# A change to a kernel

A Trainium2 kernel in raw Bass. Each change is traced through the code before it is run; then its result is given, and at the end why.

## The inputs

From the reference program:

~~~python
kernel_name = 'mk_gnn_preln_d2_gnn_r8_2edf58'
~~~

The reference program's inputs, by name, type and shape:

~~~text
x: float32 [12500, 32]
src: int32 [400000]
dst: int32 [400000]
edge_attr_3: float32 [400000, 3]
edge_weight: float32 [400000]
L0_gnn_Wq: float32 [32, 32]
L0_gnn_Wk: float32 [32, 32]
L0_gnn_Wv: float32 [32, 32]
L0_gnn_Wo: float32 [32, 32]
L1_gnn_w1: float32 [1, 64]
L1_gnn_b1: float32 [64]
L1_gnn_w2: float32 [64, 384]
L1_gnn_b2: float32 [384]
~~~

## The kernel

This version passes the check below. Parts that the changes do not touch are left out, as marked.

~~~python
from contextlib import ExitStack
from math import pi, sqrt
import concourse.bass as bass
from concourse import mybir
FP32 = mybir.dt.float32
BF16 = mybir.dt.bfloat16
FP16 = mybir.dt.float16
I32 = mybir.dt.int32
U32 = mybir.dt.uint32
ALU = mybir.AluOpType
ACT = mybir.ActivationFunctionType
AX = mybir.AxisListType
P = 128
NODES, EDGES, D = 12500, 400000, 32
HEADS, DH = 4, 8
BLOCKS = 98
NODES_PAD = P * BLOCKS
GROUP = 4
BLOCKS_UP = 100
BATCH = 5
TURNS = BLOCKS_UP // (GROUP * BATCH)
T = 54
SLOTS = 3132
CHUNKS = SLOTS // T
PAIRS = CHUNKS // 2
EDGES_PAD = P * SLOTS
TRI = 3
SIX = 2 * TRI
PACKS = 3
PACK = T // PACKS
HALF = PACK // 2 * P
TOP = float(1 << 14)
GPC = T // TRI
GPP = GPC // PACKS
TWO_PACKS = CHUNKS * PACKS // 2
SPC = T // SIX
SPP = SPC // PACKS
ROWW = 128
SP_, SC_ = 116, 27
BB = BLOCKS + 1
PARTS = 9
PART = BB // PARTS
STATE = 40
WEIGHT_AT = 1792
HC = DH + 1
SUMS = HEADS * HC
HID = 64
VU = 8
JC = 16
COLS = 32
KINDS = COLS // VU
RAD = COLS * JC
FOLDS = (3, 2, 3) * PACKS
BIG = 1.0e30
FAR = float(1 << 22)
# ... lines 56 to 61 left out
def spread(ap, n):
    return ap.rearrange("p (a o) -> p a o", o=1).to_broadcast([ap.shape[0], ap.shape[1], n])
def spread_front(ap, n):
    return ap.rearrange("p (o a) -> p o a", o=1).to_broadcast([ap.shape[0], n, ap.shape[1]])
def chain(engine, done, base=0):
    count = [0]
    def settle():
        engine.wait_ge(done, base + count[0])
    def step(instruction, hold=True):
        count[0] += 1
        instruction.then_inc(done, 1)
        if hold:
            settle()
    step.count, step.settle = count, settle
    return step
def pairs(engine, body):
    with engine.Fori(0, PAIRS - 1) as i:
        body(i, False)
    body(PAIRS - 1, True)
def pairs_apart(engine, body):
    body(0, True, False)
    with engine.Fori(1, PAIRS - 1) as i:
        body(i, False, False)
    body(PAIRS - 1, False, True)
def build_identity(pool, step, ident):
    step(pool.memset(ident[:, :], 0.0))
    step(pool.affine_select(out=ident[:, :], in_=ident[:, :], compare_op=ALU.not_equal, fill=1.0,
                            base=0, pattern=[[-1, P]], channel_multiplier=1))
def normalise(nc, vec, step, squares, x, h, mean, var, root_asked, root_done, asked):
    step(nc.vector.tensor_reduce(mean[:, :], x, axis=AX.X, op=ALU.add))
    step(nc.vector.tensor_scalar(mean[:, :], mean[:, :], 1.0 / D, None, ALU.mult))
    step(nc.vector.tensor_tensor(h, x, spread(mean[:, :], D), ALU.subtract))
    step(nc.vector.tensor_tensor(squares, h, h, ALU.mult))
    step(nc.vector.tensor_reduce(var[:, :], squares, axis=AX.X, op=ALU.add))
    step(nc.vector.tensor_scalar(var[:, :], var[:, :], 1.0 / D, 1e-5, ALU.mult, ALU.add))
    vec.sem_inc(root_asked, 1)
    vec.wait_ge(root_done, asked)
    step(nc.vector.reciprocal(var[:, :], var[:, :]))
    step(nc.vector.scalar_tensor_tensor(out=h, in0=h, scalar=0.0, in1=spread(var[:, :], D),
                                        op0=ALU.max, op1=ALU.mult))
def prologue(nc, a, k):
    with ExitStack() as ctx:
        sb = lambda name, shape, dt=FP32: ctx.enter_context(nc.sbuf_tensor(name, shape, dt))
        pb = lambda name, shape, dt=FP32: ctx.enter_context(nc.psum_tensor(name, shape, dt))
        sem = lambda name: ctx.enter_context(nc.semaphore(name))
# ... lines 107 to 153 left out
        with nc.Block() as block:
            @block.sync
            def _(sp):
# ... lines 157 to 163 left out
                with nc.allow_non_contiguous_dma(reason="one word per partition"):
                    sp.dma_start(mine_i[:, :], dst[:, 0:1]).then_inc(ends_loaded, 16)
                    sp.dma_start(last_dst[:, :], dst[:, SLOTS - 1:SLOTS]).then_inc(ends_loaded, 16)
                    sp.dma_start(prev_dst[:, :], a["dst_ext"][0:EDGES_PAD].rearrange("(p s) -> p s", s=SLOTS)[:, 0:1]).then_inc(ends_loaded, 16)
                sp.wait_ge(q_out, TURNS)
                sp.wait_ge(kv_out, TURNS)
# ... lines 170 to 176 left out
            def _(pool):
# ... lines 178 to 180 left out
                nc.gpsimd.iota(nid_i[:, :], pattern=[[1, BB]], base=0, channel_multiplier=BLOCKS).then_inc(consts_ready, 1)
                nc.gpsimd.iota(edge_i[:, :], pattern=[[0, 1]], base=0, channel_multiplier=SLOTS).then_inc(consts_ready, 1)
                nc.gpsimd.memset(ones[:, :], 1.0).then_inc(consts_ready, 1)
                step(nc.gpsimd.memset(zeros[:, :], 0.0))
# ... lines 185 to 196 left out
                for b in range(BLOCKS):
# ... lines 198 to 206 left out
                    nc.gpsimd.indirect_dma_start(
                        a["qexp"], bass.IndirectOffsetOnAxis(ap=first_i[:, b:b + 1].bitcast(U32), axis=0),
                        q[:, b, :], None, bounds_check=EDGES_PAD - 1, oob_is_err=False).then_inc(q_spread, 16)
                pool.wait_ge(q_spread, 16 * BLOCKS)
                pool.wait_ge(qfirst_here, 16)
            @block.scalar
            def _(act):
# ... lines 214 to 216 left out
                for j in range(D):
                    act.dma_start(rows[:, j * SLOTS:(j + 1) * SLOTS], zeros[:, :]).then_inc(q_filled, 16)
                act.wait_ge(root_asked, 1)
                nc.scalar.activation(var[:, :], var[:, :], ACT.Sqrt).then_inc(root_done, 1)
                with act.Fori(0, TURNS) as i:
                    act.wait_ge(turned, i + 1)
                    nc.scalar.activation(hT[:, :, :].rearrange("p g n -> p (g n)"),
                                         psT[:, :, :].rearrange("p a n -> p (a n)")[:, 0:BATCH * P],
                                         ACT.Copy).then_inc(hT_ready, 1)
                    act.wait_ge(projected, i + 1)
                    nc.scalar.activation(
                        q[:, bass.ds(i * (BATCH * GROUP), BATCH * GROUP), :].rearrange("p (g j) c -> p g j c", j=GROUP),
                        psM[:, :, 0:GROUP * 3 * D].rearrange("p g (j c) -> p g j c", j=GROUP)[:, :, :, 0:D],
                        ACT.Copy, scale=1.0 / sqrt(DH)).then_inc(q_out, 1)
            @block.tensor
            def _(pe):
# ... lines 233 to 319 left out
def attention(nc, a, k):
    with ExitStack() as ctx:
        sb = lambda name, shape, dt=FP32: ctx.enter_context(nc.sbuf_tensor(name, shape, dt))
        sem = lambda name: ctx.enter_context(nc.semaphore(name))
        T1 = T + 1
# ... lines 325 to 329 left out
        same = sb("same", [P, T1])
# ... lines 331 to 333 left out
        psQ, psD = (ctx.enter_context(nc.psum_tensor(n, [P, 2048], FP32)) for n in ("psQ", "psD"))
# ... lines 335 to 351 left out
        flags_ready, spread_ready, q_scanned, exps_asked, exps_ready = (sem(n) for n in (
            "flags_ready", "spread_ready", "q_scanned", "exps_asked", "exps_ready"))
# ... lines 354 to 358 left out
        with nc.Block() as block:
            @block.sync
            def _(sp):
                base = a["dst_ext"]
                before = base[0:EDGES_PAD].rearrange("(p s) -> p s", s=SLOTS)
                def load_src(b, at):
                    sp.dma_start(src_i[b][:, :], edges("src")[:, bass.ds(at, T)]).then_inc(src_loaded[b], 16)
                load_src(0, 0)
                load_src(1, T)
                def body(i, last):
                    for b in range(2):
                        at = i * (2 * T) + b * T
                        sp.wait_ge(dst_free, i * 2 + b + 1)
                        sp.dma_start(dst_i[b][:, 0:T], before[:, bass.ds(at, T)]).then_inc(dst_loaded[b], 16)
                        sp.dma_start(dst_i[b][:, T:T1], edges("dst")[:, bass.ds(at + (T - 1), 1)], allow_slow_non_contiguous=True).then_inc(dst_loaded[b], 16)
                        sp.wait_ge(attr_free, i * 2 + b + 1)
                        sp.dma_start(attr[b][:, :, :].rearrange("p t c -> p (t c)"),
                                     a["attr"].rearrange("(p s) c -> p (s c)", s=SLOTS)[:, bass.ds(at * 3, 3 * T)]).then_inc(attr_loaded[b], 16)
                        sp.wait_ge(q_free, i * 2 + b + 1)
                        sp.dma_start(qin[b][:, :, :].rearrange("p t c -> p (t c)"),
                                     a["qexp"].rearrange("(p s) c -> p (s c)", s=SLOTS)[:, bass.ds(at * D, D * T)]).then_inc(q_loaded[b], 16)
                        sp.wait_ge(frame_ready, i * 2 + b + 1)
                        sp.dma_start(a["frame"].rearrange("(p s) c -> p (s c)", s=SLOTS)[:, bass.ds(at * 9, 9 * T)],
# ... lines 382 to 389 left out
            def _(pool):
                with pool.Fori(0, PAIRS) as i:
                    for b in range(2):
                        pool.wait_ge(src_loaded[b], i * 16 + 16)
                        pool.wait_ge(kv_free, i * 2 + b + 1)
                        pool.sem_inc(chunk_begun, 1)
                        for t in range(T):
                            nc.gpsimd.indirect_dma_start(
                                kv[b][:, t, :], None, a["kv"],
                                bass.IndirectOffsetOnAxis(ap=src_i[b][:, t:t + 1].bitcast(U32), axis=0)).then_inc(kv_here[b], 16)
            @block.scalar
            def _(act):
# ... lines 402 to 405 left out
                with act.Fori(0, PAIRS) as i:
                    for b in range(2):
                        c1 = i * 2 + b + 1
                        act.wait_ge(rn_asked, c1)
                        nc.scalar.activation(rn[:, :], rn[:, :], ACT.Sqrt).then_inc(rn_ready, 1)
                        act.wait_ge(flags_ready, c1)
                        act.wait_ge(q_scanned, c1)
                        nc.scalar.activation(qrun, spread_front(same[:, :], D), ACT.Copy).then_inc(spread_ready, 1)
                        nc.scalar.activation(pen_c[:, :, :], spread_front(pen[:, :], HEADS), ACT.Copy).then_inc(spread_ready, 1)
                        act.wait_ge(q_loaded[b], i * 16 + 16)
                        nc.scalar.activation(qseed[:, :, 1:T1], qin[b][:, :, :].rearrange("p t c -> p c t"), ACT.Copy).then_inc(spread_ready, 1)
                        act.wait_ge(spread_ready, c1 * 3)
                        act.sem_inc(q_free, 1)
# ... lines 419 to 425 left out
                        act.wait_ge(stored[b], i * 16 + 16)
                        nc.scalar.activation(out[b][:, :, 0:SUMS], sums[:, :, 1:T1].rearrange("p c t -> p t c"), ACT.Copy).then_inc(sums_copied, 1)
                        nc.scalar.activation(out[b][:, :, SUMS:STATE], peak[:, :, 1:T1].rearrange("p c t -> p t c"), ACT.Copy).then_inc(sums_copied, 1)
                        act.wait_ge(sums_copied, c1 * 2 + 2)
                        act.dma_start(a["state"][0:EDGES_PAD, :].rearrange("(p s) c -> p (s c)", s=SLOTS)[:, bass.ds(i * (2 * T * STATE) + b * (T * STATE), T * STATE)],
                                      out[b][:, :, :].rearrange("p t c -> p (t c)")).then_inc(stored[b], 16)
                for b in range(2):
                    act.wait_ge(stored[b], 16 * (PAIRS + 1))
            @block.vector
            def _(vec):
# ... lines 436 to 441 left out
                step(v.memset(sums[:, :, T:T1], 0.0))
                step(v.memset(same[:, :], 0.0))
                step(v.memset(decay[:, :, :], -BIG))
                for primed, n in ((kv_free, 2), (dst_free, 2), (attr_free, 2), (frame_free, 2), (q_scanned, 1), (sums_copied, 2)):
                    vec.sem_inc(primed, n)
                steps = 34
                base = step.count[0]
                with vec.Fori(0, PAIRS) as i:
                    step = chain(vec, vec_done, base + i * (2 * steps))
                    for b in range(2):
                        c1 = i * 2 + b + 1
                        at = i * (2 * T) + b * T
                        vec.wait_ge(attr_loaded[b], i * 16 + 16)
                        step(v.tensor_tensor(sq[:, :, :], attr[b][:, :, :], attr[b][:, :, :], ALU.mult))
                        step(v.tensor_reduce(rn[:, :], sq[:, :, :], axis=AX.X, op=ALU.add))
                        vec.sem_inc(rn_asked, 1)
                        vec.wait_ge(dst_loaded[b], i * 32 + 32)
                        step(v.tensor_tensor(same[:, 1:T1], dst_i[b][:, 1:T1], dst_i[b][:, 0:T], ALU.is_equal))
                        vec.sem_inc(dst_free, 1)
                        step(v.tensor_scalar(pen[:, :], same[:, :], BIG, -BIG, ALU.mult, ALU.add))
                        vec.sem_inc(flags_ready, 1)
                        step(v.tensor_copy(k["same"][:, bass.ds(at, T)], same[:, 1:T1]))
                        vec.wait_ge(rn_ready, c1)
                        step(v.reciprocal(rn[:, :], rn[:, :]))
                        vec.wait_ge(frame_free, c1)
                        fr = frame[b]
                        nx, ny, nz = fr[:, :, 0], fr[:, :, 1], fr[:, :, 2]
                        step(v.tensor_tensor(fr[:, :, 0:2], attr[b][:, :, 1:3], spread(rn[:, :], 2), ALU.mult))
                        step(v.tensor_tensor(nz, attr[b][:, :, 0], rn[:, :], ALU.mult))
                        vec.sem_inc(attr_free, 1)
                        step(v.tensor_scalar(sgn[:, :], nz, 0.0, 2.0, ALU.is_ge, ALU.mult))
                        step(v.tensor_scalar(sgn[:, :], sgn[:, :], -1.0, None, ALU.add))
                        step(v.tensor_tensor(inv[:, :], sgn[:, :], nz, ALU.add))
                        step(v.reciprocal(inv[:, :], inv[:, :]))
                        step(v.scalar_tensor_tensor(out=xy[:, :], in0=ny, scalar=-1.0, in1=inv[:, :], op0=ALU.mult, op1=ALU.mult))
                        step(v.tensor_tensor(fr[:, :, 6], xy[:, :], nx, ALU.mult))
                        step(v.tensor_tensor(xy[:, :], xy[:, :], ny, ALU.mult))
# ... lines 479 to 486 left out
                        vec.wait_ge(spread_ready, c1 * 3)
                        flat = lambda x: x[:, :, :].rearrange("p c t -> p (c t)")
                        step(v.tensor_tensor_scan(flat(qrun), flat(qrun), flat(qseed), 0.0, ALU.mult, ALU.add))
                        step(v.tensor_copy(qseed[:, :, 0], qrun[:, :, T]))
                        vec.wait_ge(kv_here[b], i * (16 * T) + 16 * T)
# ... lines 492 to 495 left out
                        vec.wait_ge(sums_copied, c1 * 2)
                        step(v.tensor_tensor_scan(flat(peak), flat(pen_c), flat(score), -BIG, ALU.add, ALU.max))
                        step(v.tensor_tensor(decay[:, :, 1:T1], peak[:, :, 0:T], pen_c[:, :, 1:T1], ALU.add))
                        step(v.tensor_tensor(decay[:, :, 1:T1], decay[:, :, 1:T1], peak[:, :, 1:T1], ALU.subtract))
# ... lines 500 to 509 left out
                    assert step.count[0] == 2 * steps, step.count[0]
                vec.wait_ge(sums_copied, CHUNKS * 2 + 2)
def node_attention(nc, a, k):
    with ExitStack() as ctx:
        sb = lambda name, shape, dt=FP32: ctx.enter_context(nc.sbuf_tensor(name, shape, dt))
        pb = lambda name, shape, dt=FP32: ctx.enter_context(nc.psum_tensor(name, shape, dt))
        sem = lambda name: ctx.enter_context(nc.semaphore(name))
# ... lines 517 to 544 left out
        with nc.Block() as block:
            @block.sync
            def _(sp):
                sp.wait_ge(wo_cleared, 1)
                for j in range(GROUP):
                    sp.dma_start(wo[j * D:(j + 1) * D, j, :], a["wo"]).then_inc(wo_loaded, 16)
                for i in range(TURNS):
                    sp.wait_ge(h_ready, i + 1)
                    b0 = i * per_turn
                    sp.dma_start(a["h2"].rearrange("(p b) c -> p b c", b=BLOCKS)[:, b0:b0 + blocks_of(i), :],
                                 turned_hs[:, b0:b0 + blocks_of(i), :]).then_inc(h_stored, 16)
                sp.wait_ge(h_stored, 16 * TURNS)
            @block.gpsimd
            def _(pool):
# ... lines 559 to 564 left out
                nc.gpsimd.indirect_dma_start(a["state"], bass.IndirectOffsetOnAxis(
                    ap=k["patch_i"][:, :].bitcast(U32), axis=0), patch[:, :], None,
                    bounds_check=EDGES_PAD - 1, oob_is_err=False).then_inc(patched, 16)
                pool.wait_ge(patched, 16)
                for b in range(BLOCKS):
# ... lines 570 to 572 left out
            def _(act):
# ... lines 574 to 578 left out
                for i in range(TURNS):
                    act.wait_ge(stage_turned, i + 1)
                    nc.scalar.activation(hT[:, :, :].rearrange("p g n -> p (g n)"),
                                         psT[:, :, :].rearrange("p a n -> p (a n)")[:, 0:BATCH * P],
                                         ACT.Copy).then_inc(hT_ready, 1)
                    act.wait_ge(root_asked, i + 1)
                    nc.scalar.activation(var[:, :], var[:, :], ACT.Sqrt).then_inc(root_done, 1)
# ... lines 586 to 664 left out
def tensor_product(nc, a, k):
    with ExitStack() as ctx:
        sb = lambda name, shape, dt=FP32: ctx.enter_context(nc.sbuf_tensor(name, shape, dt))
        pb = lambda name, shape, dt=FP32: ctx.enter_context(nc.psum_tensor(name, shape, dt))
        sem = lambda name: ctx.enter_context(nc.semaphore(name))
        T1 = T + 1
        GC = SIX * COLS
        w1, b1 = sb("w1", [P, 1]), sb("b1", [P, 1])
        units = [sb(f"units{r}", [P, HALF]) for r in range(2)]
        high = [sb(f"high{r}", [P, HALF], FP16) for r in range(2)]
        low = [sb(f"low{r}", [P, HALF], FP16) for r in range(2)]
        stack = sb("stack", [P, 2, 2 * HALF], FP16)
        capped = sb("capped", [P, 2, 2 * HALF], FP16)
        whigh, wlow = sb("whigh", [P, RAD], FP16), sb("wlow", [P, RAD], FP16)
        tops, tops0, scales0, scales = sb("tops", [P, 4]), sb("tops0", [1, 8]), sb("scales0", [1, 4]), sb("scales", [P, 4])
        ones_row = sb("ones_row", [1, P])
        src_i = [sb(f"src4_{b}", [P, T], I32) for b in range(2)]
        feat = [sb(f"feat{b}", [P, T, D]) for b in range(2)]
        frame = [sb(f"frame{b}", [P, T, 9]) for b in range(2)]
        ops = [sb(f"ops{b}", [P, T, KINDS, JC]) for b in range(2)]
        parts = sb("parts", [P, T, 3, 3 * VU])
        prod = [sb(f"prod{r}", [P, SIX * KINDS, JC, VU]) for r in range(2)]
        red = [sb(f"red{b}", [P, T, COLS]) for b in range(2)]
        seed, same_c, run = sb("seed", [P, D, T1]), sb("same_c4", [P, D, T1]), k["run"]
        out = sb("out4", [P, T, D])
        raw, new = (out[:, :, :].rearrange("p t c -> p (t c)")[:, n * 768:(n + 1) * 768].rearrange("p (x c) -> p x c", x=2) for n in range(2))
        zrow = sb("zrow4", [1, D])
        ident = k["ident"]
        psR = pb("psR", [P, 2, TRI, 512])
        psS = pb("psS", [P, 512])
        psF = pb("psF", [P, 512])
        axes = psF[:, 0:9 * T].rearrange("p (t n i) -> p t n i", n=3, i=3)
        w_loaded, wrad_ready, zrow_set, rows_set = sem("w_loaded4"), sem("wrad_ready"), sem("zrow_set4"), sem("rows_set")
        tops_ready, tops_turned, scales_ready, scales_spread, units_scaled = (sem(n) for n in (
            "tops_ready", "tops_turned", "scales_ready", "scales_spread", "units_scaled"))
        src_loaded, feat_here, w_here, frame_here, stacked = ([sem(f"{n}{b}") for b in range(2)] for n in (
            "src_loaded4", "feat_here", "w_here", "frame_here", "stacked"))
        feat_free, frame_free, stored = sem("feat_free"), sem("frame_free4"), sem("stored4")
        axes_ready, axes_read = sem("axes_ready"), sem("axes_read")
        units_ready, high_ready, split_done, parts_seen = sem("units_ready"), sem("high_ready"), sem("split_done"), sem("parts_seen")
        radial_ready, prod_done, prod_ready, sum_ready, sum_free = (sem(n) for n in (
            "radial_ready", "prod_done", "prod_ready", "sum_ready", "sum_free"))
        ops_copied, turned_ready, turned_copied, ops_free, flags_ready, red_free, scanned, run_copied = (sem(n) for n in (
            "ops_copied", "turned_ready", "turned_copied", "ops_free", "flags_ready4", "red_free", "scanned", "run_copied"))
        seeded, vec_done, chunk_begun = sem("seeded"), sem("vec_done4"), sem("chunk_begun4")
        with nc.Block() as block:
            @block.sync
            def _(sp):
                sources = a["src"].rearrange("(p s) -> p s", s=SLOTS)
                frames = a["frame"].rearrange("(p s) c -> p (s c)", s=SLOTS)
                def load_src(b, at):
                    sp.dma_start(src_i[b][:, :], sources[:, bass.ds(at, T)]).then_inc(src_loaded[b], 16)
                def load_frame(b, at):
                    sp.dma_start(frame[b][:, :, :].rearrange("p t c -> p (t c)"), frames[:, bass.ds(at * 9, 9 * T)]).then_inc(frame_here[b], 16)
                def load_w(r, at):
                    for h in range(2):
                        sp.dma_start(units[r][h * HID:(h + 1) * HID, :], a["wT"][bass.ds(at + h * HALF, HALF)].rearrange("(o n) -> o n", o=1).to_broadcast([HID, HALF])
                                     ).then_inc(w_here[r], 16)
                def stack_up(r, q, first=False):
                    sp.wait_ge(split_done, q + 3)
                    sp.sem_inc(parts_seen, 1)
                    if not first:
                        sp.wait_ge(radial_ready, (q - 1) * GPP)
                    for half in range(2):
                        frm, to = slice(half * HID, (half + 1) * HID), slice(half * HALF, (half + 1) * HALF)
                        sp.dma_start(stack[0:HID, r, to], high[r][frm, :]).then_inc(stacked[r], 16)
                        sp.dma_start(stack[HID:P, r, to], low[r][frm, :]).then_inc(stacked[r], 16)
                        sp.dma_start(capped[0:HID, r, to], high[r][frm, :]).then_inc(stacked[r], 16)
# ... lines 733 to 750 left out
                def body(i, last):
                    for b in range(2):
                        c1 = i * 2 + b + 1
                        if not (last and b == 1):
                            for h in range(PACKS):
                                pack = (b + 1) * PACKS + h
                                stack_up(pack % 2, i * (2 * PACKS) + pack)
                                if not last or h == 0:
                                    load_w(pack % 2, i * (2 * T * P) + (pack + 2) * (PACK * P))
                        if not last:
                            sp.wait_ge(frame_free, c1)
                            load_frame(b, i * (2 * T) + (b + 2) * T)
                pairs(sp, body)
            @block.gpsimd
            def _(pool):
                with pool.Fori(0, PAIRS) as i:
                    for b in range(2):
                        pool.wait_ge(src_loaded[b], i * 16 + 16)
                        pool.wait_ge(feat_free, i * 2 + b + 1)
                        pool.sem_inc(chunk_begun, 1)
                        for t in range(T):
                            nc.gpsimd.indirect_dma_start(
                                feat[b][:, t, :], None, a["h2"],
                                bass.IndirectOffsetOnAxis(ap=src_i[b][:, t:t + 1].bitcast(U32), axis=0)).then_inc(feat_here[b], 16)
            @block.tensor
            def _(pe):
                def radial(i, g):
                    pack, slot = g // GPP, g // GPP % 2
                    if g % GPP == 0:
                        pe.wait_ge(stacked[slot], (i + pack // 2) * 96 + 192)
                    pe.wait_ge(prod_done, 1 * (i * (2 * GPP) + g) + 1)
                    for t in range(TRI):
                        at = ((g % GPP) * TRI + t) * P
                        nc.tensor.matmul(psR[:, g % 2, t, :], stack[:, slot, at:at + P], whigh[:, :], start=True, stop=False)
                        last_mm = nc.tensor.matmul(psR[:, g % 2, t, :], capped[:, slot, at:at + P], wlow[:, :], start=False, stop=True)
                    last_mm.then_inc(radial_ready, 1)
                def sums(i, s):
                    r, q = s % 2, i * (2 * SPP) + s
                    pe.wait_ge(sum_free, q + 2)
                    pe.wait_ge(prod_done, q * 2 + 4)
                    order = [j for j in range(FOLDS[s], JC) if not JC // 2 <= j < JC // 2 + FOLDS[s]]
                    for n, j in enumerate(order):
                        nc.tensor.matmul(psS[:, 0:GC].rearrange("p (x u) -> p x u", u=VU), ident[:, :], prod[r][:, :, j, :], start=(n == 0), stop=False)
                    pe.wait_ge(prod_ready, q + 1)
                    for j in range(FOLDS[s]):
                        last_mm = nc.tensor.matmul(psS[:, 0:GC].rearrange("p (x u) -> p x u", u=VU), ident[:, :], prod[r][:, :, j, :], start=False, stop=(j == FOLDS[s] - 1))
                    last_mm.then_inc(sum_ready, 1)
# ... lines 798 to 806 left out
                def body(i, last):
                    for s in range(2 * SPP):
                        for g in (2 * s + 2, 2 * s + 3):
                            if not last or g < 2 * GPP:
                                radial(i, g)
                        sums(i, s)
                with pe.Fori(0, TWO_PACKS - 1) as i:
                    body(i, False)
                body(TWO_PACKS - 1, True)
            @block.scalar
            def _(act):
                act.wait_ge(zrow_set, 1)
                act.dma_start(a["state2"][EDGES_PAD:EDGES_PAD + 1, :], zrow[:, :]).then_inc(stored, 16)
                sources = a["src"].rearrange("(p s) -> p s", s=SLOTS)
                def hidden(i, pack):
                    r, q, use = pack % 2, i * (2 * PACKS) + pack, i * PACKS + pack // 2
                    act.wait_ge(w_here[r], use * 32 + 32)
                    nc.scalar.activation(units[r][:, :], units[r][:, :], ACT.Relu, bias=b1[:, :], scale=w1[:, :]).then_inc(units_ready, 1)
                    act.wait_ge(units_ready, q + 1)
                    act.wait_ge(stacked[r], use * 96 + 96)
                    nc.scalar.activation(high[r][:, :], units[r][:, :], ACT.Copy).then_inc(high_ready, 1)
                def show_axes(b, copies, last_use):
                    act.wait_ge(axes_read, copies)
                    nc.scalar.activation(psF[:, 0:9 * T], frame[b][:, :, :].rearrange("p t c -> p (t c)"), ACT.Copy).then_inc(axes_ready, 1)
                    if last_use:
                        act.wait_ge(axes_ready, copies + 1)
                        act.sem_inc(frame_free, 1)
                def scalars(b, c):
                    act.wait_ge(feat_here[b], (c - b) * (8 * T) + 16 * T)
                    act.wait_ge(ops_free, c + 1)
                    nc.scalar.activation(ops[b][:, :, 0:2, 0:VU], feat[b][:, :, 0:VU].rearrange("p t (o v) -> p t o v", o=1).to_broadcast([P, T, 2, VU]), ACT.Copy).then_inc(ops_copied, 1)
                def turned(b, c):
                    act.wait_ge(turned_ready, c + 1)
                    nc.scalar.activation(ops[b][:, :, 0, VU:JC], ops[b][:, :, 1, VU:JC], ACT.Copy).then_inc(turned_copied, 1)
                    nc.scalar.activation(ops[b][:, :, 2, 0:VU], ops[b][:, :, 3, VU:JC], ACT.Copy, scale=-1.0).then_inc(turned_copied, 1)
                    nc.scalar.activation(ops[b][:, :, 3, 0:VU], ops[b][:, :, 2, VU:JC], ACT.Copy).then_inc(turned_copied, 1)
                def seed_scalars(b, c):
                    act.wait_ge(sum_free, c * SPC + SPC + 2)
                    act.wait_ge(scanned, c * 2 + 1)
                    nc.scalar.activation(seed[:, 0:VU, 1:T1], red[b][:, :, 0:VU].rearrange("p t u -> p u t"), ACT.Copy).then_inc(seeded, 1)
                def flags(c, at):
                    act.wait_ge(scanned, c * 2 + 1)
                    nc.scalar.activation(same_c[:, :, 1:T1], spread_front(k["same"][:, bass.ds(at, T)], D), ACT.Copy).then_inc(flags_ready, 1)
                def store(c, at):
                    act.wait_ge(scanned, c * 2 + 3)
                    act.wait_ge(stored, c * 16 + 16)
                    nc.scalar.activation(out[:, :, :], run[:, :, 1:T1].rearrange("p c t -> p t c"), ACT.Copy).then_inc(run_copied, 1)
                    act.wait_ge(run_copied, c + 2)
                    act.dma_start(a["state2"][0:EDGES_PAD, :].rearrange("(p s) c -> p (s c)", s=SLOTS)[:, bass.ds(at * D, T * D)],
                                  out[:, :, :].rearrange("p t c -> p (t c)")).then_inc(stored, 16)
                act.wait_ge(rows_set, 1)
                act.wait_ge(units_scaled, 1)
                for pack in range(PACKS):
                    hidden(0, pack)
                act.wait_ge(frame_here[0], 16)
                nc.scalar.activation(psF[:, 0:9 * T], frame[0][:, :, :].rearrange("p t c -> p (t c)"), ACT.Copy).then_inc(axes_ready, 1)
                scalars(0, 0)
                turned(0, 0)
                def body(i, first, last):
                    for b in range(2):
                        c = i * 2 + b
                        at = i * (2 * T) + b * T
                        more = not (last and b == 1)
                        for s in range(SPC):
                            if s == 0:
                                act.wait_ge(red_free, c + 1)
                            act.wait_ge(sum_ready, c * SPC + s + 1)
                            nc.scalar.activation(red[b][:, s * SIX:(s + 1) * SIX, :].rearrange("p t c -> p (t c)"),
                                                 psS[:, 0:GC], ACT.Copy, scale=scales[:, 2:3]).then_inc(sum_free, 1)
                            if s == 0 and not last:
                                act.dma_start(src_i[b][:, :], sources[:, bass.ds(at + 2 * T, T)]).then_inc(src_loaded[b], 16)
                            if s == 0 and not (first and b == 0):
                                show_axes(1 - b, c * 2, True)
                                seed_scalars(1 - b, c - 1)
                            if s == 4 and more:
                                act.wait_ge(frame_here[1 - b], (c + b) * 8 + 16)
                                show_axes(1 - b, c * 2 + 1, False)
                            if s == 5 and not (first and b == 0):
                                store(c - 1, at - T)
                            if s == 5:
                                flags(c, at)
                            if s == 5 and more:
                                scalars(1 - b, c + 1)
                            if s % 3 == 0 and more:
                                hidden(i, (b + 1) * PACKS + s // 3)
                            if s == 7 and more:
                                turned(1 - b, c + 1)
                pairs_apart(act, body)
                show_axes(1, CHUNKS * 2 - 1, True)
                seed_scalars(1, CHUNKS - 1)
                store(CHUNKS - 1, SLOTS - T)
                act.wait_ge(stored, 16 * (CHUNKS + 1))
            @block.vector
            def _(vec):
                v = nc.vector
                for primed, n in ((feat_free, 2), (prod_done, 2), (sum_free, 2), (ops_free, 2),
                                  (red_free, 2), (scanned, 1), (run_copied, 1), (split_done, 2),
                                  (stacked[0], 96), (stacked[1], 96)):
                    vec.sem_inc(primed, n)
                step = chain(vec, vec_done)
                step(v.memset(zrow[:, :], 0.0))
                vec.sem_inc(zrow_set, 1)
                step(v.memset(capped[HID:P, :, :], TOP))
                step(v.memset(ones_row[:, :], 1.0))
                step(v.memset(tops[:, :], 0.0))
                step(v.memset(same_c[:, :, 0:1], 0.0))
                step(v.memset(run[:, :, T:T1], 0.0))
                vec.sem_inc(rows_set, 1)
                vec.wait_ge(w_loaded, 160)
                for x in range(2):
                    block_of = lambda lo, n: raw[:, x, lo:lo + n].rearrange("p (u v) -> p u v", u=VU)
                    r11 = raw[:, x, 192:384].rearrange("p (u v f) -> p u v f", u=VU, f=3)
                    to = [new[:, x, n * 128:(n + 1) * 128].rearrange("p (j u) -> p u j", j=JC) for n in range(3)]
                    along, across = to[1][:, :, VU:JC], to[2][:, :, VU:JC]
                    for out_, frm, coef in (
                            (to[0][:, :, 0:VU], block_of(0, 64), N0 * C0),
                            (to[0][:, :, VU:JC], block_of(64, 64), N0 * C1 / sqrt(3.0)),
                            (to[1][:, :, 0:VU], block_of(128, 64), N1 * C1 / sqrt(3.0)),
                            (to[2][:, :, 0:VU], r11[:, :, :, 1], N1 * C1 / sqrt(6.0)),
                            (along, r11[:, :, :, 2], N1 * C2 * 2.0 / 3.0),
                            (across, r11[:, :, :, 2], -N1 * C2 / 3.0)):
                        step(v.tensor_scalar(out_, frm, coef, None, ALU.mult), hold=False)
                    step.settle()
                    for out_ in (along, across):
                        step(v.scalar_tensor_tensor(out=out_, in0=r11[:, :, :, 0], scalar=N1 * C0 / sqrt(3.0), in1=out_, op0=ALU.mult, op1=ALU.add))
                def magnitude(to, x):
                    step(v.tensor_reduce(to, x, axis=AX.X, op=ALU.max, apply_absolute_value=True))
                flat_prod = [prod[j][:, :, :, :].rearrange("p x j u -> p (x j u)")[:, 0:SLOTS // 2] for j in range(2)]
                magnitude(tops[:, 0:1], flat_prod[0])
                magnitude(tops[:, 1:2], flat_prod[1])
# ... lines 937 to 946 left out
                def power_of_two(x):
                    step(v.tensor_scalar(x, x, 1.0e-12, None, ALU.max))
                    step(v.tensor_scalar(x.bitcast(I32), x.bitcast(I32), 0x7F800000, None, ALU.bitwise_and))
# ... lines 950 to 982 left out
                def split(i, pack):
                    r, q = pack % 2, i * (2 * PACKS) + pack
                    vec.wait_ge(high_ready, q + 1)
                    v.tensor_tensor(low[r][:, :], units[r][:, :], high[r][:, :], ALU.subtract).then_inc(split_done, 1)
                for pack in range(PACKS):
                    split(0, pack)
                def components(step, b, c, n, copies):
                    def add_up(n):
                        return v.tensor_reduce(ops[b][:, :, n + 1, VU:JC], parts[:, :, n, :].rearrange("p t (i u) -> p t u i", i=3), axis=AX.X, op=ALU.add)
                    if n < 3:
                        if n == 0:
                            vec.wait_ge(feat_here[b], (c - b) * (8 * T) + 16 * T)
                            vec.wait_ge(axes_ready, copies)
                        step(v.tensor_tensor(parts[:, :, n, :].rearrange("p t (i u) -> p t i u", i=3),
                                             feat[b][:, :, VU:D].rearrange("p t (i u) -> p t i u", i=3),
                                             axes[:, :, n, :].rearrange("p t (i o) -> p t i o", o=1).to_broadcast([P, T, 3, VU]), ALU.mult), hold=False)
                        return
                    step.settle()
                    if n == 3:
                        vec.sem_inc(axes_read, 1)
                        vec.wait_ge(ops_copied, c + 1)
                        vec.sem_inc(feat_free, 1)
                        step(add_up(0), hold=False)
                        step(add_up(1), hold=False)
                    else:
                        add_up(2).then_inc(turned_ready, 1)
                def products(b, c, s):
# ... lines 1010 to 1015 left out
                    for half in range(2):
                        g = 2 * s + half
                        vec.wait_ge(radial_ready, c * GPC + g + 1)
                        v.tensor_tensor(prod[r][:, half * TRI * KINDS:(half + 1) * TRI * KINDS, :, :],
                                        psR[:, g % 2, :, :].rearrange("p t (x j u) -> p (t x) j u", j=JC, u=VU),
                                        ops[b][:, g * TRI:(g + 1) * TRI, :, :].rearrange("p t x (j o) -> p (t x) j o", o=1).to_broadcast([P, TRI * KINDS, JC, VU]),
                                        ALU.mult).then_inc(prod_done, 1)
                def fold(b, c, s):
                    r, q = (b * SPC + s) % 2, c * SPC + s
                    vec.wait_ge(prod_done, q * 2 + 4)
                    v.tensor_tensor(prod[r][:, :, 0:FOLDS[s], :], prod[r][:, :, 0:FOLDS[s], :], prod[r][:, :, JC // 2:JC // 2 + FOLDS[s], :], ALU.add).then_inc(prod_ready, 1)
                def finish(step, b, c, n, copies):
                    flat = lambda x, lo, hi: x[:, lo:hi, :].rearrange("p c t -> p (c t)")
                    if n < 3:
                        if n == 0:
                            vec.wait_ge(sum_free, c * SPC + SPC + 2)
                            vec.wait_ge(axes_ready, copies)
                        step(v.tensor_tensor(parts[:, :, n, :].rearrange("p t (o u) -> p t o u", o=3),
                                             red[b][:, :, (n + 1) * VU:(n + 2) * VU].rearrange("p t (o u) -> p t o u", o=1).to_broadcast([P, T, 3, VU]),
                                             axes[:, :, n, :].rearrange("p t (i o) -> p t i o", o=1).to_broadcast([P, T, 3, VU]), ALU.mult), hold=False)
                        return
                    step.settle()
                    if n == 3:
                        vec.sem_inc(axes_read, 1)
                        vec.sem_inc(red_free, 1)
                    elif n == 4:
                        vec.wait_ge(scanned, c * 2 + 1)
                        step(v.tensor_copy(seed[:, :, 0], run[:, :, T]), hold=False)
                        step(v.tensor_reduce(seed[:, VU:D, 1:T1].rearrange("p x t -> p t x"),
                                             parts[:, :, :, :].rearrange("p t n x -> p t x n"), axis=AX.X, op=ALU.add), hold=False)
                    else:
                        if n == 5:
                            vec.wait_ge(seeded, c + 1)
                            vec.wait_ge(flags_ready, c + 1)
                            vec.wait_ge(run_copied, c + 1)
                        lo = (n - 5) * (D // 2)
                        v.tensor_tensor_scan(flat(run, lo, lo + D // 2), flat(same_c, lo, lo + D // 2),
                                             flat(seed, lo, lo + D // 2), 0.0, ALU.mult, ALU.add).then_inc(scanned, 1)
                for n in range(5):
                    components(step, 0, 0, n, 1)
                base, per_chunk = step.count[0], 10
                of_finish = 5
                before = {1: (0, 1), 2: (2,), 3: (3, 4), 4: (5, 6)}
                ahead = {5: (0,), 6: (1, 2), 7: (3,), 8: (4,)}
                def body(i, first, last):
                    step = chain(vec, vec_done, base + i * (2 * per_chunk) - (0 if first else of_finish))
                    for b in range(2):
                        c = i * 2 + b
                        for s in range(SPC):
                            products(b, c, s)
                            if not (first and b == 0):
                                for n in before.get(s, ()):
                                    finish(step, 1 - b, c - 1, n, c * 2 + 1)
                            if not (last and b == 1):
                                for n in ahead.get(s, ()):
                                    components(step, 1 - b, c + 1, n, c * 2 + 2)
                            if s % 3 == 2 and not (last and b == 1):
                                split(i, (b + 1) * PACKS + s // 3)
                            fold(b, c, s)
                        vec.sem_inc(ops_free, 1)
                pairs_apart(vec, body)
                step = chain(vec, vec_done, base + (CHUNKS - 1) * per_chunk)
                for n in range(7):
                    finish(step, 1, CHUNKS - 1, n, CHUNKS * 2)
                vec.wait_ge(run_copied, CHUNKS + 1)
def node_sums(nc, a, k):
    with ExitStack() as ctx:
        sb = lambda name, shape, dt=FP32: ctx.enter_context(nc.sbuf_tensor(name, shape, dt))
        pb = lambda name, shape, dt=FP32: ctx.enter_context(nc.psum_tensor(name, shape, dt))
        sem = lambda name: ctx.enter_context(nc.semaphore(name))
# ... lines 1086 to 1096 left out
        with nc.Block() as block:
            @block.sync
            def _(sp):
                for i in range(TURNS):
                    sp.wait_ge(x_ready, i + 1)
                    b0 = i * per_turn
                    sp.dma_start(a["out"].rearrange("(p b) c -> p b c", b=BLOCKS)[:, b0:b0 + blocks_of(i), :],
                                 k["res"][:, b0:b0 + blocks_of(i), :]).then_inc(x_stored, 16)
                sp.wait_ge(x_stored, 16 * TURNS)
            @block.gpsimd
            def _(pool):
                nc.gpsimd.indirect_dma_start(patch[:, :], None, a["state2"], bass.IndirectOffsetOnAxis(
                    ap=k["end_i"][:, :].bitcast(U32), axis=0)).then_inc(patch_here, 16)
                pool.wait_ge(patch_ready, 1)
                nc.gpsimd.indirect_dma_start(a["state2"], bass.IndirectOffsetOnAxis(
                    ap=k["patch_i"][:, :].bitcast(U32), axis=0), patch[:, :], None,
                    bounds_check=EDGES_PAD - 1, oob_is_err=False).then_inc(patched, 16)
                pool.wait_ge(patched, 16)
                for b in range(BLOCKS):
                    nc.gpsimd.indirect_dma_start(state[:, b, :], None, a["state2"], bass.IndirectOffsetOnAxis(
                        ap=k["last_i"][:, b:b + 1].bitcast(U32), axis=0)).then_inc(sums_here[b // per_turn], 16)
            @block.tensor
            def _(pe):
                pe.wait_ge(tail_ready, 1)
                nc.tensor.transpose(psA[0:D, 0, :], tail[:, 0, :], k["ident"][:, :])
                nc.tensor.transpose(psA[0:D, 1, :], tail[:, 1, :], k["ident"][:, :]).then_inc(turned, 1)
                pe.wait_ge(carry_ready, 1)
                nc.tensor.transpose(psB[:, :], totals[:, 0:P], k["ident"][0:D, 0:D]).then_inc(carry_back, 1)
            @block.vector
            def _(vec):
                v = nc.vector
                step = chain(vec, vec_done)
                step(v.tensor_copy(tail[:, 0, :], k["run"][:, :, T]))
                step(v.tensor_copy(tail[:, 1, :], k["whole"][:, :].to_broadcast([P, D])))
                vec.sem_inc(tail_ready, 1)
# ... lines 1132 to 1147 left out
                                         state[:, at, VU:D].rearrange("p b (o u) -> p b u o", o=3), ALU.add))
                    vec.sem_inc(x_ready, 1)
def gnn_kernel(nc, a):
    with ExitStack() as ctx:
        sb = lambda name, shape, dt=FP32: ctx.enter_context(nc.sbuf_tensor(name, shape, dt))
        k = {
            "ident": sb("ident", [P, P]),
            "res": sb("res", [P, BLOCKS, D]),
            "q_first": sb("q_first", [P, D]),
            "last_i": sb("last_i", [P, BLOCKS], I32),
            "whole": sb("whole", [P, 1]),
            "end_i": sb("end_i", [P, 1], I32),
            "patch_i": sb("patch_i", [P, 1], I32),
        }
        prologue(nc, a, k)
        k["same"] = sb("same_all", [P, SLOTS])
        with ExitStack() as states:
            k["peak"] = states.enter_context(nc.sbuf_tensor("peak", [P, HEADS, T + 1], FP32))
            k["sums"] = states.enter_context(nc.sbuf_tensor("sums", [P, SUMS, T + 1], FP32))
            attention(nc, a, k)
            node_attention(nc, a, k)
        k["run"] = sb("run", [P, D, T + 1])
        tensor_product(nc, a, k)
        node_sums(nc, a, k)
def kernel(x, src, dst, edge_attr_3, edge_weight, L0_gnn_Wq, L0_gnn_Wk, L0_gnn_Wv, L0_gnn_Wo,
           L1_gnn_w1, L1_gnn_b1, L1_gnn_w2, L1_gnn_b2):
    import numpy as np
    import concourse.bacc as bacc
    from concourse.bass_utils import run_bass_kernel_spmd
    def padded(array, rows, value=0):
        array = np.asarray(array)
        fill = np.full((rows - array.shape[0],) + array.shape[1:], value, array.dtype)
        return np.ascontiguousarray(np.concatenate([array, fill]))
    dst_pad = padded(dst, EDGES_PAD, NODES)
    weights = padded(edge_weight, EDGES_PAD).reshape(P, SLOTS)
    arrays = {
        "x": padded(x, NODES_PAD),
# ... lines 1185 to 1194 left out
    }
    nc = bacc.Bacc("TRN2", target_bir_lowering=False, num_devices=1)
    a = {n: nc.dram_tensor(f"in_{n}", v.shape, mybir.dt.from_np(v.dtype), kind="ExternalInput").ap() for n, v in arrays.items()}
    for name, shape in (("kv", (NODES_PAD, 2 * D)), ("q", (NODES_PAD, D)), ("qexp", (EDGES_PAD, D)), ("ptr", (NODES_PAD, 2)),
                        ("state", (EDGES_PAD + 2, STATE)), ("h2", (NODES_PAD, D)), ("frame", (EDGES_PAD, 9)), ("state2", (EDGES_PAD + 1, D))):
        a[name] = nc.dram_tensor(f"scratch_{name}", shape, FP32, kind="Internal").ap()
    a["out"] = nc.dram_tensor("out_x", (NODES_PAD, D), FP32, kind="ExternalOutput").ap()
# ... lines 1202 to 1205 left out
~~~

## The check

Each version is built for the chip and then run in the instruction-level simulator with its race detector on. The run must end, and the outputs must be finite and agree with the reference within bounds. A version can fail by a data race, a semaphore race, a deadlock, NaN or inf, wrong values, a read of memory that it has not written, or a refusal by the build. The simulator fills memory that was never written with NaN and refuses most reads of bytes that still belong to an earlier tile. The race detector takes semaphore waits and drains, with what follows from them, as order. Queue order serves between TensorE's matmuls and transposes, except in the row-tile case below; on another engine it does not order a compute instruction's write after an earlier compute instruction's read, whatever the distance. It also counts as data races, when nothing orders them, two engines on one PSUM bank and 32-partition quadrant, reads included; two matmuls from different row tiles of one tiling mode into one bank and quadrant; and two Pool instructions in which different Q7 cores both read or both write the same 16 partitions, the cores being counted from each operand's start partition. A wait on an engine's compute instruction covers its earlier compute instructions. Most reads of SBUF or PSUM bytes last written under another tensor's name are refused, padding included.

## Change 1, to the kernel above

~~~diff
--- before.py
+++ after.py
@@ -460,7 +460,7 @@
                         vec.sem_inc(dst_free, 1)
                         step(v.tensor_scalar(pen[:, :], same[:, :], BIG, -BIG, ALU.mult, ALU.add))
                         vec.sem_inc(flags_ready, 1)
-                        step(v.tensor_copy(k["same"][:, bass.ds(at, T)], same[:, 1:T1]))
+                        step(v.tensor_copy(k["same"][:, bass.ds(i * 2 + b, 1), :].rearrange("p c t -> p (c t)"), same[:, :]))
                         vec.wait_ge(rn_ready, c1)
                         step(v.reciprocal(rn[:, :], rn[:, :]))
                         vec.wait_ge(frame_free, c1)
@@ -685,7 +685,7 @@
         parts = sb("parts", [P, T, 3, 3 * VU])
         prod = [sb(f"prod{r}", [P, SIX * KINDS, JC, VU]) for r in range(2)]
         red = [sb(f"red{b}", [P, T, COLS]) for b in range(2)]
-        seed, same_c, run = sb("seed", [P, D, T1]), sb("same_c4", [P, D, T1]), k["run"]
+        seed, run = sb("seed", [P, D, T1]), k["run"]
         out = sb("out4", [P, T, D])
         raw, new = (out[:, :, :].rearrange("p t c -> p (t c)")[:, n * 768:(n + 1) * 768].rearrange("p (x c) -> p x c", x=2) for n in range(2))
         zrow = sb("zrow4", [1, D])
@@ -693,6 +693,7 @@
         psR = pb("psR", [P, 2, TRI, 512])
         psS = pb("psS", [P, 512])
         psF = pb("psF", [P, 512])
+        same_c = psF[:, 0:VU * T1].rearrange("p (c t) -> p c t", t=T1)
         axes = psF[:, 0:9 * T].rearrange("p (t n i) -> p t n i", n=3, i=3)
         w_loaded, wrad_ready, zrow_set, rows_set = sem("w_loaded4"), sem("wrad_ready"), sem("zrow_set4"), sem("rows_set")
         tops_ready, tops_turned, scales_ready, scales_spread, units_scaled = (sem(n) for n in (
@@ -842,13 +843,13 @@
                     nc.scalar.activation(ops[b][:, :, 3, 0:VU], ops[b][:, :, 2, VU:JC], ACT.Copy).then_inc(turned_copied, 1)
                 def seed_scalars(b, c):
                     act.wait_ge(sum_free, c * SPC + SPC + 2)
-                    act.wait_ge(scanned, c * 2 + 1)
+                    act.wait_ge(scanned, c * KINDS + 1)
                     nc.scalar.activation(seed[:, 0:VU, 1:T1], red[b][:, :, 0:VU].rearrange("p t u -> p u t"), ACT.Copy).then_inc(seeded, 1)
-                def flags(c, at):
-                    act.wait_ge(scanned, c * 2 + 1)
-                    nc.scalar.activation(same_c[:, :, 1:T1], spread_front(k["same"][:, bass.ds(at, T)], D), ACT.Copy).then_inc(flags_ready, 1)
+                def flags(c):
+                    act.wait_ge(axes_read, c * 2 + 3)
+                    nc.scalar.activation(same_c, spread_front(k["same"][:, bass.ds(c, 1), :].rearrange("p c t -> p (c t)"), VU), ACT.Copy).then_inc(flags_ready, 1)
                 def store(c, at):
-                    act.wait_ge(scanned, c * 2 + 3)
+                    act.wait_ge(scanned, c * KINDS + KINDS + 1)
                     act.wait_ge(stored, c * 16 + 16)
                     nc.scalar.activation(out[:, :, :], run[:, :, 1:T1].rearrange("p c t -> p t c"), ACT.Copy).then_inc(run_copied, 1)
                     act.wait_ge(run_copied, c + 2)
@@ -870,6 +871,12 @@
                         for s in range(SPC):
                             if s == 0:
                                 act.wait_ge(red_free, c + 1)
+                            if s == 4 and not (first and b == 0):
+                                flags(c - 1)
+                            if s == 5 and more:
+                                act.wait_ge(scanned, c * KINDS + 1)
+                                act.wait_ge(frame_here[1 - b], (c + b) * 8 + 16)
+                                show_axes(1 - b, c * 2 + 1, False)
                             act.wait_ge(sum_ready, c * SPC + s + 1)
                             nc.scalar.activation(red[b][:, s * SIX:(s + 1) * SIX, :].rearrange("p t c -> p (t c)"),
                                                  psS[:, 0:GC], ACT.Copy, scale=scales[:, 2:3]).then_inc(sum_free, 1)
@@ -878,13 +885,8 @@
                             if s == 0 and not (first and b == 0):
                                 show_axes(1 - b, c * 2, True)
                                 seed_scalars(1 - b, c - 1)
-                            if s == 4 and more:
-                                act.wait_ge(frame_here[1 - b], (c + b) * 8 + 16)
-                                show_axes(1 - b, c * 2 + 1, False)
                             if s == 5 and not (first and b == 0):
                                 store(c - 1, at - T)
-                            if s == 5:
-                                flags(c, at)
                             if s == 5 and more:
                                 scalars(1 - b, c + 1)
                             if s % 3 == 0 and more:
@@ -894,6 +896,7 @@
                 pairs_apart(act, body)
                 show_axes(1, CHUNKS * 2 - 1, True)
                 seed_scalars(1, CHUNKS - 1)
+                flags(CHUNKS - 1)
                 store(CHUNKS - 1, SLOTS - T)
                 act.wait_ge(stored, 16 * (CHUNKS + 1))
             @block.vector
@@ -909,7 +912,6 @@
                 step(v.memset(capped[HID:P, :, :], TOP))
                 step(v.memset(ones_row[:, :], 1.0))
                 step(v.memset(tops[:, :], 0.0))
-                step(v.memset(same_c[:, :, 0:1], 0.0))
                 step(v.memset(run[:, :, T:T1], 0.0))
                 vec.sem_inc(rows_set, 1)
                 vec.wait_ge(w_loaded, 160)
@@ -1039,7 +1041,7 @@
                         vec.sem_inc(axes_read, 1)
                         vec.sem_inc(red_free, 1)
                     elif n == 4:
-                        vec.wait_ge(scanned, c * 2 + 1)
+                        vec.wait_ge(scanned, c * KINDS + 1)
                         step(v.tensor_copy(seed[:, :, 0], run[:, :, T]), hold=False)
                         step(v.tensor_reduce(seed[:, VU:D, 1:T1].rearrange("p x t -> p t x"),
                                              parts[:, :, :, :].rearrange("p t n x -> p t x n"), axis=AX.X, op=ALU.add), hold=False)
@@ -1048,9 +1050,10 @@
                             vec.wait_ge(seeded, c + 1)
                             vec.wait_ge(flags_ready, c + 1)
                             vec.wait_ge(run_copied, c + 1)
-                        lo = (n - 5) * (D // 2)
-                        v.tensor_tensor_scan(flat(run, lo, lo + D // 2), flat(same_c, lo, lo + D // 2),
-                                             flat(seed, lo, lo + D // 2), 0.0, ALU.mult, ALU.add).then_inc(scanned, 1)
+                        for kind in range((n - 5) * 2, (n - 5) * 2 + 2):
+                            lo = kind * VU
+                            v.tensor_tensor_scan(flat(run, lo, lo + VU), flat(same_c, 0, VU),
+                                                 flat(seed, lo, lo + VU), 0.0, ALU.mult, ALU.add).then_inc(scanned, 1)
                 for n in range(5):
                     components(step, 0, 0, n, 1)
                 base, per_chunk = step.count[0], 10
@@ -1160,7 +1163,7 @@
             "patch_i": sb("patch_i", [P, 1], I32),
         }
         prologue(nc, a, k)
-        k["same"] = sb("same_all", [P, SLOTS])
+        k["same"] = sb("same_all", [P, CHUNKS, T + 1])
         with ExitStack() as states:
             k["peak"] = states.enter_context(nc.sbuf_tensor("peak", [P, HEADS, T + 1], FP32))
             k["sums"] = states.enter_context(nc.sbuf_tensor("sums", [P, SUMS, T + 1], FP32))
~~~

### Trace

1. Hunks in diff order.
   - Attention: the copy into `k["same"]` now writes row `i*2+b` of a [P, CHUNKS, 55] tensor, with all 55 columns of `same`.
   - tensor_product: SBUF `same_c4` goes; `same_c` becomes psF columns 0:440, the bank that holds `axes` (0:486).
   - `seed_scalars`, `store` and finish n==4: `scanned` waits scaled from 2 to KINDS per chunk.
   - `flags(c)`: waits `axes_read` instead of `scanned` and writes psF.
   - ACT body: `flags(c-1)` moves to s==4, before the `sum_ready` wait. The second `show_axes` moves to s==5, behind a new `scanned` wait. The old calls go.
   - ACT tail: `flags(CHUNKS - 1)` is added between `seed_scalars` and `store`.
   - Vector: the memset of `same_c` column 0 goes; two scans of 16 rows become four of 8.
   - gnn_kernel: `same_all` becomes [P, 58, 55].

2. Constants: T=54, T1=55, CHUNKS=58, PAIRS=29, SPC=9, GPC=18, KINDS=32//8=4. 8*55=440 fp32 and 9*54=486 both fit the 512 of one bank.

3. Does column 0 of each flag row hold zero? `step(v.memset(same[:, :], 0.0))` sets it, and the loop's `is_equal` writes only `same[:, 1:T1]`. The copy takes all 55 columns, so the row start is 0 and the whole psF block is written by `flags` before a scan. The removed memset is replaced.

4. `same_all` grows from 3132 to 3190 words, 232 bytes; `same_c4` frees 32*55*4 = 7040 bytes in tensor_product. Growth in attention is small. Any other reader of `k["same"]` would lie in left-out lines.

5. Are the new operands legal? ScalarE writes fp32 to PSUM, and VectorE scans with one PSUM input and one SBUF input. The Trainium skill's PSUM page allows a VectorE instruction at most one tensor input from PSUM, and there is one (`same_c`). The output `run` is in SBUF. This closes.

6. Scan counts. `scanned` is primed with 1 and each chunk adds 4 (two calls, two kinds each). After finish(c') it is 4c'+5. `store(c)` waits 4c+5, and finish n==4 and `seed_scalars` wait 4c+1, the value before chunk c's scans. All agree. At n==5 `step.settle()` covers the seed writes of n==4, and the four scans write disjoint rows of `run`.

7. psF sharing, chunk 0 then chunk 1.
   - Chunk 0: the first copy gives `axes_ready`=1; components(0) makes `axes_read`=1. At s==5 ACT waits `scanned`>=1 (primed) and `axes_read`>=1, then gives `axes_ready`=2. components(1) n==0 waits 2, and n==3 makes `axes_read`=2.
   - Chunk 1, s==0: `show_axes(0, 2, True)` waits 2 and gives `axes_ready`=3. finish(0) n==0 waits 1*2+1=3; n==3 settles, then makes `axes_read`=3.
   - s==4: `flags(0)` waits 0*2+3=3 and writes psF. The scans wait `flags_ready`>=1 and bring `scanned` to 5. s==5 waits 1*4+1=5 before overwriting psF.
   
   Each bank handoff is ordered, since settle waits for completion before the `sem_inc` and scans increment on completion. The PSUM page's bank × quadrant rule is kept here.

8. Middle trip, chunk c. When finish(c-1) n==3 has run, components 0..c have added c+1 and finishes 0..c-1 have added c, so `axes_read`=2c+1. `flags(c-1)` waits 2(c-1)+3=2c+1. It passes exactly.

9. Could the earlier position of `flags` stall the middle trips? Vector at s=4 waits for `flags_ready`. ACT reaches s==4 once sum 3 is copied, which needs fold(3), done before Vector's s=4. `hidden` at s==3 needs the weights loaded after stack_up(3c+2), whose split was at the end of the previous chunk, and that stack's completion. PE's radials for products(4) precede sums(3). At s==5 ACT's `scanned` wait needs finish n==5,6, which need flags already issued and `run_copied`>=c, given by the previous chunk's store. Vector's components n==0 at s=5 needs `show_axes`, which ACT issues before waiting for sum 5. No cycle.

10. End of the loop, chunk 57 (last, b==1). `flags(56)` waits 56*2+3=115: components 0..57 give 58, finishes 0..56 give 57, total 115. It passes. `more` is false, so s==5 has neither the `scanned` wait nor `show_axes`. `store(56)` waits `scanned`>=229, so chunk 56's scans are done before the tail's `show_axes(1, 115, True)` rewrites psF. That write waits `axes_read`>=115, which holds, and `axes_ready` becomes 116.

11. Tail. Vector's finish(57) n==0 waits `axes_ready`>=116, and n==3 adds the last `axes_read`: 58 + 58 = 116. ACT's `flags(57)` runs `act.wait_ge(axes_read, c * 2 + 3)` with c=57, that is 117. Is there another increment? components(58) does not run: `if not (last and b == 1)` guards it. Neither the primed list nor the other printed lines touch `axes_read`; the two `vec.sem_inc(axes_read, 1)` lines are all. An additional hidden increment would also have let `show_axes` overwrite axes before they are read, in the version that passes, so the count is not open there.

12. Consequence: ACT never passes 117. `flags_ready` stays at 57, while Vector's finish(57) n==5 waits `vec.wait_ge(flags_ready, c + 1)`, that is 58. Vector waits for ACT, ACT for an increment that no instruction makes; `store(57)` and node_sums are never reached. This is independent of schedule.

13. Weighing: the psF handoffs, the scan counts and the operands close. The wait formula assumes components run one chunk ahead, which fails only for the last chunk. The expected first failure is a hang at the tail's `flags(CHUNKS - 1)`, with `axes_read` stopped at 116.

Verdict before the run: it deadlocks (chance of passing: 3 in 100).

### Result

The version deadlocked.

~~~text
DeadlockException: Deadlock detected!
simulate(): machine quiescent with 6 timeline(s) still parked — deadlock:
  The program has branches, so an instruction said to be still to come may never run.
  Core 0: ACT is stuck at I-4371 (Activation, kernel.py:850): axes_read (Sem222) is 116 and must be >= 117. Everything found on this core that adds to it has run; DVE I-5425 (EventSemaphore, just before kernel.py:1045) is the last in program order.
  Core 0: DVE is stuck at I-5434 (EventSemaphore, just before kernel.py:1055): flags_ready4 (Sem236) is 57 and must be >= 58. ACT I-4371 (Activation, kernel.py:850) would add 1, but ACT is stuck at it.
  Core 0: SP is stuck at I-5453 (EventSemaphore, just before kernel.py:1106): barrier_Pool_Activation_PE_DVE_SP_release (Sem97) is 0 and must be >= 1. PL I-5456 (EventSemaphore, just before kernel.py:1111) would add 4, but comes 1 instruction after I-5455, where PL is stuck; 1 more instruction would add to it.
  Core 0: PE is stuck at I-5449 (EventSemaphore, just before kernel.py:1124): barrier_Pool_Activation_PE_DVE_SP_release (Sem97) is 0 and must be >= 1. PL I-5456 (EventSemaphore, just before kernel.py:1111) would add 4, but comes 1 instruction after I-5455, where PL is stuck; 1 more instruction would add to it.
  Core 0: PL is stuck at I-5455 (EventSemaphore): barrier_Pool_Activation_PE_DVE_SP_gather (Sem96) is 2 and must be >= 4. ACT I-5446 (Drain, just after kernel.py:856) would add 1, but comes 5 instructions after I-4371, where ACT is stuck; 5 more instructions would add to it.
~~~

## Trying a fix

Steps 11 and 12 already found this: ACT at I-4371 is `flags(CHUNKS - 1)` waiting for `axes_read` 117 at its final 116, and DVE's wait for `flags_ready4` 58 follows. The tail needs its own count, `CHUNKS * 2`, passed by the caller as `show_axes` takes `copies`.

~~~diff
--- before.py
+++ after.py
@@ -846,6 +846,6 @@
                     act.wait_ge(scanned, c * KINDS + 1)
                     nc.scalar.activation(seed[:, 0:VU, 1:T1], red[b][:, :, 0:VU].rearrange("p t u -> p u t"), ACT.Copy).then_inc(seeded, 1)
-                def flags(c):
-                    act.wait_ge(axes_read, c * 2 + 3)
+                def flags(c, reads):
+                    act.wait_ge(axes_read, reads)
                     nc.scalar.activation(same_c, spread_front(k["same"][:, bass.ds(c, 1), :].rearrange("p c t -> p (c t)"), VU), ACT.Copy).then_inc(flags_ready, 1)
                 def store(c, at):
@@ -873,5 +873,5 @@
                                 act.wait_ge(red_free, c + 1)
                             if s == 4 and not (first and b == 0):
-                                flags(c - 1)
+                                flags(c - 1, c * 2 + 1)
                             if s == 5 and more:
                                 act.wait_ge(scanned, c * KINDS + 1)
@@ -897,5 +897,5 @@
                 show_axes(1, CHUNKS * 2 - 1, True)
                 seed_scalars(1, CHUNKS - 1)
-                flags(CHUNKS - 1)
+                flags(CHUNKS - 1, CHUNKS * 2)
                 store(CHUNKS - 1, SLOTS - T)
                 act.wait_ge(stored, 16 * (CHUNKS + 1))
~~~

In the trips `c * 2 + 1` equals the old count. In the tail 116 is reached only by finish(57) at n==3, after its last read of `axes`, so `flags` still overwrites psF safely. The four scans then bring `scanned` to 233, which the last `store` awaits. No space or semaphore is added. What stays open is a left-out reader of `k["same"]` that the zero column could upset, which seems unlikely. Chance of passing: 90 in 100.

The patched version passed the check.

The run confirms the three hunks together: with 116 awaited in the tail, the kernel ends with outputs within bounds. It does not test them singly, and the patched version was not run on a chip. The patch cures the fault: the overwrite of psF still waits for the last settled read of `axes`. Nothing of the change is given up. The reader of `k["same"]` that the forecast left open was a guess at left-out lines; this pass shows no fault there.

## Why change 1 failed

A wait for at least a count passes only if increments that do not themselves depend on that wait bring the semaphore to the count. Here the code's own arithmetic gives `axes_read` 58 + 58 = 116, and the tail's `flags` asks for 117. Before the change `same_c` had SBUF of its own, `flags` waited on `scanned`, and its last call stood inside the loop, so no count of `axes_read` bore on it. A chip would hang too (not run): the Trainium skill's page on debugging hangs lists unsatisfiable semaphore waits as a cause.

The trace in hindsight. Steps 11 and 12 decided it, and the message bears out both. Steps 6, 8 and 10 hold in the recount. The result settles that no left-out line adds the missing increment to `axes_read`. It also shows that all 57 loop calls of `flags` passed, as steps 8 to 10 expected. Step 4 left other readers of `k["same"]` open in left-out lines; the patched version keeps the new layout, so the check finds no fault there.

To carry over. When a wait's count is a formula of the chunk index, recount it at the first and the last call, where a guard may leave out an increment that the formula counts. A contributor that runs a chunk ahead is one such case.
